# A change to a kernel

A Trainium2 kernel in Tile for eight cores. Each change is traced through the code before it is run; then its result is given, and at the end why.

## The reference

~~~python
import numpy as np
import jax
import jax.numpy as jnp
def _softmax(x, axis=-1):
    return jax.nn.softmax(x, axis=axis)
def _gelu(x):
    return jax.nn.gelu(x, approximate=True)
def _silu(x):
    return jax.nn.silu(x)
def _sigmoid(x):
    return jax.nn.sigmoid(x)
def _layernorm(x, axis=-1, eps=1e-05):
    m = jnp.mean(x, axis=axis, keepdims=True)
    v = jnp.var(x, axis=axis, keepdims=True)
    return (x - m) / jnp.sqrt(v + eps)
def _scatter_add(tgt, idx, src, axis=0):
    return tgt.at[idx].add(src)
def _segment_sum(src, seg, n):
    return jax.ops.segment_sum(src, seg, n)
kernel_name = 'mk_seq_preln_d1_jaxref_r4_2909f6'
def setup_float32(seed: int=0):
    np.random.seed(seed)
    _w = jnp.asarray
    def _L0_attn_setup():
        import jax, jax.numpy as jnp
        import numpy as np
        B, S, D, H = (2, 512, 256, 16)
        HD = D // H
        key = jax.random.key(0)
        k0, k1, k2 = jax.random.split(key, 3)
        return {'x': jax.random.normal(k0, (B, S, D), jnp.float32), 'qkv_w': jax.random.normal(k1, (D, 3 * D), jnp.float32) / np.sqrt(D).astype(np.float32), 'qkv_b': jnp.zeros((3 * D,), jnp.float32), 'out_w': jax.random.normal(k2, (D, D), jnp.float32) / np.sqrt(D).astype(np.float32), 'out_b': jnp.zeros((D,), jnp.float32)}
    _L0_attn_in = _L0_attn_setup()
    def _L0_ffn_setup():
        import jax, jax.numpy as jnp
        import numpy as np
        B, L, D = (2, 256, 256)
        HID, E, K = (512, 8, 2)
        key = jax.random.key(0)
        ks = jax.random.split(key, 4)
        std = 0.02
        return {'x': jax.random.normal(ks[0], (B, L, D), dtype=jnp.float32), 'router_scale': jnp.ones((D,), dtype=jnp.float32), 'router_w': jax.random.normal(ks[1], (D, E), dtype=jnp.float32) * std, 'gating_w': jax.random.normal(ks[2], (E, 2, HID, D), dtype=jnp.float32) * std, 'linear_w': jax.random.normal(ks[3], (E, HID, D), dtype=jnp.float32) * std, 'per_expert_scale': jnp.ones((E,), dtype=jnp.float32)}
    _L0_ffn_in = _L0_ffn_setup()
    _d = {'L0_attn_x': _L0_attn_in['x'], 'L0_attn_qkv_w': _L0_attn_in['qkv_w'], 'L0_attn_qkv_b': _L0_attn_in['qkv_b'], 'L0_attn_out_w': _L0_attn_in['out_w'], 'L0_attn_out_b': _L0_attn_in['out_b'], 'L0_ffn_router_scale': _L0_ffn_in['router_scale'], 'L0_ffn_router_w': _L0_ffn_in['router_w'], 'L0_ffn_gating_w': _L0_ffn_in['gating_w'], 'L0_ffn_linear_w': _L0_ffn_in['linear_w'], 'L0_ffn_per_expert_scale': _L0_ffn_in['per_expert_scale']}
    _x0 = _d['L0_attn_x']
    _d['L0_attn_x'] = jax.random.normal(jax.random.fold_in(jax.random.key(0), 1), (8, 1024, 256), dtype=_x0.dtype)
    del _x0
    return _d
def reference_float32(L0_attn_x, L0_attn_qkv_w, L0_attn_qkv_b, L0_attn_out_w, L0_attn_out_b, L0_ffn_router_scale, L0_ffn_router_w, L0_ffn_gating_w, L0_ffn_linear_w, L0_ffn_per_expert_scale):
    def _L0_attn_ref(x, qkv_w, qkv_b, out_w, out_b):
        import jax, jax.numpy as jnp
        import numpy as np
        B, S, D, H = (2, 512, 256, 16)
        HD = D // H
        b, s, d = x.shape
        h, hd = (H, d // H)
        scale = 1.0 / np.sqrt(hd).astype(np.float32)
        qkv = (x @ qkv_w + qkv_b).reshape(b, s, 3, h, hd)
        q, k, v = (qkv[:, :, 0], qkv[:, :, 1], qkv[:, :, 2])
        logits = jnp.einsum('bqhd,bkhd->bhqk', q, k)
        causal_mask = jnp.triu(jnp.ones((s, s), bool), 1)
        logits = jnp.where(causal_mask, -jnp.inf, logits) * scale
        att = jax.nn.softmax(logits, axis=-1)
        out = jnp.einsum('bhqk,bkhd->bqhd', att, v).reshape(b, s, d)
        return out @ out_w + out_b
    def _L0_ffn_ref(x, router_scale, router_w, gating_w, linear_w, per_expert_scale):
        import jax, jax.numpy as jnp
        import numpy as np
        B, L, D = (2, 256, 256)
        HID, E, K = (512, 8, 2)
        d = x.shape[-1]
        var = jnp.mean(jnp.square(x), axis=-1, keepdims=True)
        r_in = x * jax.lax.rsqrt(var + 1e-06)
        r_in = r_in * jax.lax.rsqrt(jnp.array(d, dtype=r_in.dtype)) * router_scale
        logits = jnp.dot(r_in, router_w).astype(jnp.float32)
        probs = jax.nn.softmax(logits, axis=-1)
        _, top_k_idx = jax.lax.top_k(logits, K)
        indicator = jax.nn.one_hot(top_k_idx, probs.shape[-1], dtype=probs.dtype)
        gate_weights = indicator.sum(axis=-2) * probs
        renorm = jnp.sum(gate_weights, axis=-1, keepdims=True)
        renorm = jnp.where(renorm > 0.0, renorm, 1.0)
        weights = probs / renorm
        top_k_w = jnp.take_along_axis(weights, top_k_idx, axis=-1)
        combine = jnp.einsum('blke,blk->ble', indicator, top_k_w)
        combine = combine * per_expert_scale
        gate0 = jnp.einsum('bld,ehd->bleh', x, gating_w[:, 0])
        gate1 = jnp.einsum('bld,ehd->bleh', x, gating_w[:, 1])
        act = jax.nn.gelu(gate0) * gate1
        out = jnp.einsum('bleh,ehd,ble->bld', act, linear_w, combine)
        return out.astype(x.dtype)
    x = L0_attn_x
    x = x + _L0_attn_ref(_layernorm(x, axis=-1), L0_attn_qkv_w, L0_attn_qkv_b, L0_attn_out_w, L0_attn_out_b)
    x = x + _L0_ffn_ref(_layernorm(x, axis=-1), L0_ffn_router_scale, L0_ffn_router_w, L0_ffn_gating_w, L0_ffn_linear_w, L0_ffn_per_expert_scale)
    return x
_drawn_inputs = setup_float32
def setup_float32(seed=0):
    import zlib
    import numpy as np
    out = dict(_drawn_inputs(seed))
    spreads = {'L0_attn_qkv_b': (0.0, 0.1),
     'L0_attn_out_b': (0.0, 0.1),
     'L0_ffn_router_scale': (1.0, 0.6),
     'L0_ffn_per_expert_scale': (1.0, 0.6)}
    factors = {'L0_ffn_router_w': 3.619, 'L0_ffn_gating_w': 3.128, 'L0_ffn_linear_w': 3.125}
    for name, (base, spread) in spreads.items():
        noise = np.random.default_rng([zlib.crc32(name.encode()), seed]).standard_normal(out[name].shape)
        drawn = base * np.exp(spread * noise) if base else spread * noise
        out[name] = jnp.asarray(drawn.astype(out[name].dtype))
    for name, factor in factors.items():
        out[name] = (out[name] * factor).astype(out[name].dtype)
    return out
def setup_inputs():
    return {k: jnp.asarray(v).astype(jnp.bfloat16) for k, v in setup_float32(0).items()}
def reference(**inputs):
    out = reference_float32(**{k: v.astype(jnp.float32) for k, v in inputs.items()})
    return jax.tree.map(lambda v: v.astype(jnp.bfloat16), out)
~~~

## The kernel

This version passes the check below. Parts that the changes do not touch are left out, as marked.

~~~python
import concourse.bass as bass
import concourse.tile as tile
from concourse import mybir
BF = mybir.dt.bfloat16
HF = mybir.dt.float16
F32 = mybir.dt.float32
I32 = mybir.dt.int32
U32 = mybir.dt.uint32
ALU = mybir.AluOpType
ACT = mybir.ActivationFunctionType
NT = 1024
D = 256
H = 16
HD = 16
E = 8
HID = 512
CH = 256
NCH = NT // CH
C = 128
LAST = NCH - 1
SHIFT = -0.5
SUM_LO = 3.0e-5
SUM_HI = 60000.0
TH_SCALE = 0.5 / (64.0 * 16.0)
FW = 16
def input_shard_spec():
    return {"L0_attn_x": (("core_a", "core_b", "hbm"), None, None)}
def bcast(ap, n):
    return ap.unsqueeze(len(ap.shape)).to_broadcast(list(ap.shape) + [n])
class Buf:
    def __init__(self, name, ring, make):
        self.name, self.ring, self.make = name, ring, make
        self.spare = None
        self.tile = None
        self.writers = []
        self.left = 0
        self.end = 0.0
    def __getitem__(self, k):
        return self.tile[k]
class Ring:
    def __init__(self, n):
        self.n, self.held = n, []
    def free_at(self, k):
        k -= self.n - len(self.held)
        if k <= 0:
            return 0.0
        ends = sorted(b.end for b in self.held if not b.left)
        return ends[k - 1] if len(ends) >= k else None
    def take(self, b):
        if len(self.held) == self.n:
            self.held.remove(min((x for x in self.held if not x.left), key=lambda x: x.end))
        self.held.append(b)
class Task:
    def __init__(self, alts, reads, writes, mode, table, bias, lock):
        self.lock = lock
        self.alts, self.reads, self.writes = alts, reads, writes
        self.mode, self.table, self.bias = mode, table, bias
        self.after = []
        self.succ = []
        self.wait = 0
        self.ready = 0.0
        self.prio = 0.0
class Plan:
    LAT = {"PE": 0.2, "ACT": 0.2, "DVE": 0.1, "POOL": 0.1, "SP": 2.3, "LATE": 0.0}
    def __init__(self):
        self.tasks = []
        self.rings = {}
        self.locks = {}
        self.log = []
        self.slack = 0.7
        self.last_exp, self.over = None, False
        self.warm, self.warm_until = None, 0.0
    def buf(self, pool, shape, dt, name, tag=None, bufs=None, ring=None):
        tag = tag or name
        if tag not in self.rings:
            self.rings[tag] = Ring(ring or bufs or 1)
        kw = {} if bufs is None else {"bufs": bufs}
        return Buf(name, self.rings[tag], lambda: pool.tile(shape, dt, name=name, tag=tag, **kw))
    def task(self, alts, reads=(), writes=(), after=(), order=(), mode=None, table=None, bias=0.0, boost=0.0, lock=None, early=False):
        if lock:
            self.locks[lock] = self.locks.get(lock, 0) + 1
        t = Task(alts, list(reads), list(writes), mode, table, bias, lock)
        deps = {}
        for b in t.reads:
            for w in b.writers:
                if w is not t:
                    deps[id(w)] = w
        for w in after:
            deps[id(w)] = w
        t.boost = boost
        t.early = early
        t.order = {id(w) for w in order if id(w) not in deps}
        for w in order:
            deps[id(w)] = w
        t.after = list(deps.values())
        for w in t.after:
            w.succ.append(t)
        for b in t.writes:
            b.writers.append(t)
        for b in {id(b): b for b in t.reads + t.writes}.values():
            b.left += 1
        self.tasks.append(t)
        return t
    def cost(self, t):
        return min(c for c, _ in t.alts.values())
    def lat(self, t):
        return min(self.LAT[e] for e in t.alts)
    def run(self):
        for t in reversed(self.tasks):
            t.prio = self.cost(t) + t.bias + max([(0.0 if id(t) in s.order else self.lat(t)) + s.prio for s in t.succ], default=0.0)
            t.wait = len(t.after)
        for t in self.tasks:
            t.prio += t.boost
        free = {e: 0.0 for e in self.LAT}
        mode, table, lock = None, None, None
        ready = [t for t in self.tasks if t.wait == 0]
        done = 0
        cols = []
        while ready:
            best = None
            for e in free:
                cands = []
                for t in ready:
                    if e == "ACT" and len(t.alts) > 1 and not t.early and not self.over:
                        continue
                    if e not in t.alts or (e == "ACT" and lock and t.lock != lock):
                        continue
                    s = max(t.ready, free[e])
                    ok = True
                    need = {}
                    for b in t.writes:
                        if b.tile is None:
                            need[b.ring] = need.get(b.ring, 0) + 1
                            f = b.ring.free_at(need[b.ring])
                            if b.spare and self.over:
                                f2 = b.spare[0].free_at(1)
                                if f2 is not None and (f is None or f2 < f):
                                    f = f2
                            if f is None:
                                ok = False
                                break
                            s = max(s, f)
                    if ok:
                        c = t.alts[e][0]
                        if e == "PE" and t.mode != mode:
                            c += 0.11
                        if e == "ACT" and t.table and t.table != table:
                            c += 1.28
                        cands.append((t.prio, -s, c, t))
                if not cands:
                    continue
                cands.sort(key=lambda x: (-x[0], -x[1]))
                pick = cands[0]
                for x in cands[1:]:
                    if -pick[1] <= free[e] + 0.05:
                        break
                    if -x[1] < -pick[1] and -x[1] + x[2] <= -pick[1] + (self.slack if e == "PE" else 0.15):
                        pick = x
                if best is None or (-pick[1], -pick[0]) < (best[0], -best[3].prio):
                    best = (-pick[1], e, pick[2], pick[3])
                elif best[3] is pick[3] and -pick[1] + pick[2] < best[0] + best[2]:
                    best = (-pick[1], e, pick[2], pick[3])
            if best is None:
                raise AssertionError("plan is stuck: " + str([(t.ready, [getattr(b, "name", "") for b in t.writes]) for t in ready]) + str({k: [(b.name, b.left) for b in r.held] for k, r in self.rings.items() if len(r.held) == r.n and any(b.left for b in r.held)}))
            s, e, c, t = best
            if e == "PE":
                n = int((s - free[e] - 0.1) / 0.27)
                recent = sum(k for w, k in cols if w > free[e] - 3.4)
                n = min(n, 8, -int((recent - 3600) // 512))
                if n > 0 and mode is None and self.warm and s < self.warm_until:
                    f = self.warm[0].free_at(1)
                    if f is not None and f <= free[e] + 0.05:
                        self.warm[1](n)
                        cols.append((free[e], 512 * n))
                cols.append((s, 512 if t.mode == 32 else 3000 * c if t.mode == 33 else 1800 * c))
            for b in t.writes:
                if b.tile is None:
                    if b.spare and self.over:
                        f, f2 = b.ring.free_at(1), b.spare[0].free_at(1)
                        if f2 is not None and (f is None or f2 < f):
                            b.ring, b.make = b.spare
                    b.tile = b.make()
                    b.ring.take(b)
            t.alts[e][1]()
            self.log.append((s, e, c, t.writes[0].name if t.writes else "-"))
            end = s + c
            if e != "LATE":
                free[e] = end
            if e == "PE":
                mode = t.mode
            if e == "ACT" and t.table:
                table = t.table
            if t.lock:
                self.locks[t.lock] -= 1
                lock = t.lock if self.locks[t.lock] else None
            for b in {id(b): b for b in t.reads + t.writes}.values():
                b.left -= 1
                b.end = max(b.end, end + 0.1)
            if t is self.last_exp:
                self.over = True
            ready.remove(t)
            done += 1
            for u in t.succ:
                u.wait -= 1
                u.ready = max(u.ready, end + (0.0 if id(t) in u.order else self.LAT[e]))
                if u.wait == 0:
                    ready.append(u)
        assert done == len(self.tasks)
        self.total = max(free.values())
class K:
    def __init__(self, tc, ins, outs):
        self.tc, self.nc, self.ins, self.outs = tc, tc.nc, ins, outs
    def run(self):
        tc = self.tc
        with (
            tc.sbuf_pool(name="const", bufs=1) as self.cp,
            tc.sbuf_pool(name="work", bufs=2) as self.wp,
            tc.psum_pool(name="ps", bufs=3) as self.ps,
            tc.psum_pool(name="pm", bufs=2) as self.pm,
        ):
            with tc.manual_schedule():
                self.program()
    def c(self, shape, dt, name):
        return self.cp.tile(shape, dt, name=name, tag=name)
    def kb(self, shape, dt, name):
        return self.plan.buf(self.cp, shape, dt, name, ring=1)
    def w(self, shape, dt, name, bufs=2):
        return self.plan.buf(self.wp, shape, dt, name, bufs=bufs)
    def m(self, shape, dt, name):
        b = self.plan.buf(self.pm, shape, dt, name, tag="m", ring=2)
        b.spare = (self.plan.rings.setdefault("s", Ring(3)), lambda: self.ps.tile(shape, dt, name=name, tag="s"))
        return b
    def s(self, name):
        return self.plan.buf(self.ps, [128, 2, 512], F32, name, tag="s", ring=3)
    def T(self, eng, cost, fn, reads=(), writes=(), after=(), **kw):
        return self.plan.task({eng: (cost, fn)}, reads, writes, after, **kw)
    def token(self, reads, delay, after=()):
        b = self.plan.buf(None, None, None, f"tok{len(self.plan.tasks)}")
        b.tile = b
        self.T("LATE", delay, lambda: None, reads, [b], after)
        return b
    def evac(self, out, in_, n, reads, writes, act=False, **kw):
        nc = self.nc
        alts = {"DVE": (n / 960 + 0.07, lambda: nc.vector.tensor_copy(out(), in_()))}
        if True:
            alts["ACT"] = (n / 1200 + 0.06, lambda: nc.scalar.copy(out(), in_()))
        return self.plan.task(alts, reads, writes, **kw)
# ... lines 248 to 265 left out
    def keep_clock(self, n):
        nc = self.nc
        d = self.pm.tile([128, 512], F32, name="warm", tag="m")
        for i in range(4 * n):
            nc.tensor.matmul(d[:, i % 4 * 128:(i % 4 + 1) * 128], lhsT=self.ones[:], rhs=self.ones[:], start=True, stop=True)
# ... lines 271 to 327 left out
    def consts(self):
# ... lines 329 to 337 left out
        def mk_stats():
            nc.gpsimd.memset(self.chk[:], 0.0)
            nc.gpsimd.memset(self.okv[:], 0.0)
            nc.gpsimd.memset(self.cnt[:], 0.0)
            lon_i = self.c([128, 8], I32, "lon_i")
            nc.gpsimd.iota(lon_i[:], pattern=[[128, 8]], base=1, channel_multiplier=1)
            nc.gpsimd.tensor_scalar(self.lon[:], lon_i[:], SUM_LO, None, op0=ALU.mult)
        T("POOL", 0.8, mk_stats, [self.xtok[0]], [self.chk, self.okv, self.cnt, self.lon])
        tri = self.kb([128, 128], BF, "tri")
        def mk_tri():
            nc.gpsimd.memset(tri[:], 1.0)
            nc.gpsimd.affine_select(out=tri[:], in_=tri[:], compare_op=ALU.is_gt, fill=0.0,
                                    base=0, pattern=[[1, 128]], channel_multiplier=-1)
# ... lines 351 to 363 left out
        def mk_wr():
            for k in range(2):
                nc.vector.tensor_scalar(wr32[:, k, :], self.rw[:, k, :], self.rsc[:, k:k + 1], 64.0, op0=ALU.mult, op1=ALU.mult)
            nc.vector.tensor_copy(self.wr[:, :, 0, :], wr32[:])
            nc.vector.tensor_tensor(self.wr[:, :, 1, :], wr32[:], self.wr[:, :, 0, :], op=ALU.subtract)
# ... lines 369 to 374 left out
        def mk_pb():
            for k in range(2):
                nc.tensor.matmul(pb[:, 0:D], lhsT=self.qb[:, 4 + k:5 + k], rhs=self.wo[:, k, :], start=(k == 0), stop=(k == 1))
# ... lines 378 to 381 left out
        def split():
            nc.vector.tensor_copy(obh[:], ob32[:])
            nc.vector.tensor_tensor(obl[:], ob32[:], obh[:], op=ALU.subtract)
        T("DVE", 0.6, split, [ob32], [obh, obl])
        pbb = self.m([128, D], F32, "pbb")
        def spread():
            nc.tensor.matmul(pbb[:], lhsT=self.ones[0:1, :], rhs=obh[:], start=True, stop=False)
            nc.tensor.matmul(pbb[:], lhsT=self.ones[0:1, :], rhs=obl[:], start=False, stop=True)
# ... lines 390 to 402 left out
        for t in range(NCH - 1):
            xg = nc.dram_tensor(f"xg{t}", [E * C, D], HF)
            yg = nc.dram_tensor(f"yg{t}", [E * C, D], BF)
# ... lines 406 to 413 left out
        def stats():
            for j in range(2):
                nc.vector.bn_stats(st[:, j, :], xin(j))
            for j in range(2):
                nc.vector.bn_aggr(mv[:, j, :], st[:, j, :])
# ... lines 419 to 421 left out
        def rstd():
            nc.gpsimd.tensor_scalar(ve[:], mv[:, :, 1], 1e-5, None, op0=ALU.add)
            nc.gpsimd.tensor_tensor(rs[:], ve[:], self.mhalf[:, 0:2], op=ALU.pow)
# ... lines 425 to 432 left out
        def norm():
            for j in range(2):
                nc.vector.tensor_scalar(h[:, j, :], xt[:, j, :], mv[:, j, 0:1], rs[:, j:j + 1], op0=ALU.subtract, op1=ALU.mult)
        T("DVE", 0.55, norm, [mv, rs], [h])
        pt = self.m([128, 2, 2, 128], HF, "pt")
        def tr():
            for j in range(2):
                for k in range(2):
                    nc.tensor.transpose(pt[:, k, j, :], h[:, j, k * 128:(k + 1) * 128], self.ident[:])
# ... lines 442 to 450 left out
        def proj(ps, c0):
            for g in range(2):
                for k in range(2):
                    nc.tensor.matmul(ps[:, g, :], lhsT=self.wqkv[:, k, c0 + g * 128:c0 + (g + 1) * 128], rhs=hT[:, k, :], start=(k == 0), stop=(k == 1))
# ... lines 455 to 469 left out
        def vproj():
            for j in range(2):
                for k in range(2):
                    nc.tensor.matmul(pv[:, j, :], lhsT=hT[:, k, j * 128:(j + 1) * 128], rhs=self.wqkv[:, k, 512:768], start=(k == 0), stop=(k == 1))
# ... lines 474 to 479 left out
    def attention(self, t, exps):
# ... lines 481 to 483 left out
        for G in range(2):
            for par in range(2):
# ... lines 486 to 488 left out
                for ci, c in enumerate(cs):
# ... lines 490 to 493 left out
                    def scores(tiles=tiles, c=c, lo=lo, kT=kT, G=G, par=par):
                        for kb in range(2):
                            for s in range(4):
                                r = slice(32 * s, 32 * s + 32)
                                o = slice(0, 256) if kb == 0 else slice(256, 512 - lo)
                                nc.tensor.matmul(tiles[s // 2][:, s % 2, o], lhsT=kT[r, par, G, kb * 128:(kb + 1) * 128],
                                                 rhs=qT[r, G, (lo if kb else 0):256], start=True, stop=True, tile_position=(32 * s, 0))
# ... lines 501 to 503 left out
                    for half in range(2):
# ... lines 505 to 508 left out
                        e = T("ACT", 0.905 if c < t else 0.69,
                              lambda p=p, w=w, s=tiles[half]: nc.scalar.activation(p[:, :, 0:w], s[:, :, 0:w], ACT.Exp, scale=0.25, bias=SHIFT),
                              [tiles[half]], [p], order=hold, table="exp")
                        exps.append(e)
                        if c == t:
                            def mask(p=p):
                                dv = p[:].rearrange("p s (a b) -> p s a b", a=2)[:, :, :, 0:128]
                                nc.gpsimd.affine_select(out=dv, in_=dv, compare_op=ALU.is_ge, fill=0.0, base=0,
                                                        pattern=[[0, 2], [0, 2], [1, 128]], channel_multiplier=-1)
                            T("POOL", 0.64, mask, [p], [p])
                def av(cs=cs, pss=pss, acc=acc, G=G, par=par):
                    ops = [(ci, c, j) for ci, c in enumerate(cs) for j in range(2)]
                    for i, (ci, c, j) in enumerate(ops):
                        q0 = 128 if (c == t and j == 1) else 0
                        for s in range(4):
                            hh = 8 * G + 2 * s + par
                            nc.tensor.matmul(acc[32 * s:32 * s + 32, q0:], lhsT=self.v[c][:, j, hh, :],
                                             rhs=pss[ci][s // 2][:, s % 2, j * 256:j * 256 + 256 - q0],
                                             start=(i == 0), stop=(i == len(ops) - 1), tile_position=(0, 32 * s))
# ... lines 528 to 534 left out
                def tr(ac=ac, pt=pt):
                    for qb in range(2):
                        nc.tensor.transpose(pt[:, qb].rearrange("p s d -> p (s d)"), ac[:, qb * 128:(qb + 1) * 128], self.ident[:])
                T("PE", 0.17, tr, [ac], [pt, at])
                rec = self.w([128, 2, 4], F32, "rec")
                def norm(pt=pt, rec=rec, G=G, par=par):
                    nc.vector.reciprocal(rec[:], pt[:, :, :, HD])
                    av_ = at[:].rearrange("p j (g s a d) -> p j g a s d", g=2, s=4, a=2)[:, :, G, par]
                    nc.vector.tensor_tensor(av_, pt[:, :, :, 0:HD], bcast(rec[:], HD), op=ALU.mult)
                T("DVE", 0.45, norm, [pt], [rec, at])
                def check(rec=rec):
                    tmp = self.wp.tile([128, 2, 4], F32, name="ctmp", tag="ctmp")
                    nc.gpsimd.tensor_tensor(tmp[:], rec[:], bcast(self.lon[:, 2 * t:2 * t + 2], 4), op=ALU.mult)
                    nc.gpsimd.tensor_scalar(tmp[:], tmp[:], 1.0, None, op0=ALU.is_le)
                    nc.gpsimd.tensor_tensor(self.chk[:], self.chk[:], tmp[:], op=ALU.add)
                    nc.gpsimd.tensor_scalar(tmp[:], rec[:], 1.0 / SUM_HI, None, op0=ALU.is_ge)
                    nc.gpsimd.tensor_tensor(self.chk[:], self.chk[:], tmp[:], op=ALU.add)
                T("POOL", 0.4, check, [rec, self.lon, self.chk], [self.chk])
        return at
    def post(self, t, at):
# ... lines 555 to 557 left out
        def tr():
            for j in range(2):
                for k in range(2):
                    nc.tensor.transpose(pt[:, k, j, :], at[:, j, k * 128:(k + 1) * 128], self.ident[:])
# ... lines 562 to 565 left out
        def oproj():
            for j in range(2):
                for k in range(2):
                    nc.tensor.matmul(po[:, j, :], lhsT=aT[:, k, j * 128:(j + 1) * 128], rhs=self.wo[:, k, :], start=(k == 0), stop=(k == 1))
# ... lines 570 to 576 left out
        def norm():
            for j in range(2):
                nc.vector.tensor_scalar(h32[:, j, :], x2[:, j, :], mv[:, j, 0:1], rs[:, j:j + 1], op0=ALU.subtract, op1=ALU.mult)
# ... lines 580 to 582 left out
        def finite():
            tmp = self.wp.tile([128, 2], F32, name="ftmp", tag="ftmp")
            nc.gpsimd.tensor_scalar(tmp[:], mv[:, :, 1], 1.0e30, None, op0=ALU.is_le)
            nc.gpsimd.tensor_tensor(self.okv[:], self.okv[:], tmp[:], op=ALU.add)
        T("POOL", 0.3, finite, [mv, self.okv], [self.okv])
        rr = self.w([128, 2], F32, "rr")
        def rscale():
            nc.gpsimd.tensor_tensor(rr[:], rs[:], rs[:], op=ALU.mult)
            nc.gpsimd.tensor_tensor(rr[:], rr[:], mv[:, :, 1], op=ALU.mult)
            nc.gpsimd.tensor_scalar(rr[:], rr[:], 1e-6, None, op0=ALU.add)
            nc.gpsimd.tensor_tensor(rr[:], rr[:], self.mhalf[:, 0:2], op=ALU.pow)
# ... lines 594 to 598 left out
            def tr16(src=src, p16=p16):
                for j in range(2):
                    for k in range(2):
                        nc.tensor.transpose(p16[:, k, j, :], src[:, j, k * 128:(k + 1) * 128], self.ident[:])
# ... lines 603 to 613 left out
        def prefix():
            nc.tensor.matmul(pc[:, 0, :], lhsT=self.tri[:], rhs=sel[:, 0, :], start=True, stop=tail)
            if not tail:
                nc.tensor.matmul(pc[:, 0, :], lhsT=self.ones[0:1, :], rhs=self.ebr[:], start=False, stop=True)
            nc.tensor.matmul(pc[:, 1, :], lhsT=self.ones[:], rhs=sel[:, 0, :], start=True, stop=False)
            nc.tensor.matmul(pc[:, 1, :], lhsT=self.tri[:], rhs=sel[:, 1, :], start=False, stop=tail)
            if not tail:
                nc.tensor.matmul(pc[:, 1, :], lhsT=self.ones[0:1, :], rhs=self.ebr[:], start=False, stop=True)
            for j in range(2):
                nc.tensor.matmul(pc[:, 2, :], lhsT=self.ones[:], rhs=sel[:, j, :], start=(j == 0), stop=(j == 1))
# ... lines 624 to 630 left out
        def slots():
            tmp = self.wp.tile([128, 2, 2, 8], F32, name="tmp", tag="tmp")
            nc.vector.tensor_tensor(tmp[:], mk[:], pc[:, 0:2].unsqueeze(2).to_broadcast([128, 2, 2, 8]), op=ALU.mult)
            sl = self.wp.tile([128, 4], F32, name="sl", tag="sl")
            nc.vector.tensor_reduce(sl[:].rearrange("p (j w) -> p j w", j=2), tmp[:], axis=mybir.AxisListType.X, op=ALU.add)
            nc.vector.tensor_copy(slot[:], sl[:])
        T("DVE", 0.6, slots, [mk, pc], [slot])
        scat = []
        def scatter(j, w):
            ins_ = nc.gpsimd.indirect_dma_start(
                out=self.xg[t][:, :], out_offset=bass.IndirectOffsetOnAxis(ap=slot[:, 2 * j + w:2 * j + w + 1], axis=0),
                in_=hb[:, j, :], in_offset=None, bounds_check=E * C - 1, oob_is_err=False)
            for prev in scat:
                self.tc.declare_no_dep(ins_.ins, prev.ins, reason="rows of two scatters never coincide")
            scat.append(ins_)
# ... lines 646 to 650 left out
    def logits(self, pl, hT):
        terms = [(k, i, o) for k in range(2) for i, o in ((0, 0), (0, 1), (1, 0))]
        for j in range(2):
            for n, (k, i, o) in enumerate(terms):
                self.nc.tensor.matmul(pl[:, j, :], lhsT=hT[:, i, k, j * 128:(j + 1) * 128], rhs=self.wr[:, k, o, :],
                                      start=(n == 0), stop=(n == len(terms) - 1))
    def top2(self, pl, lg, m8, i8, mk, sel):
        nc = self.nc
        nc.vector.tensor_copy(lg[:], pl[:])
        for j in range(2):
            nc.vector.max(m8[:, j, :], lg[:, j, :])
        for j in range(2):
            nc.vector.max_index(i8[:, j, :], m8[:, j, :], lg[:, j, :])
        i2 = self.wp.tile([128, 2, 2], F32, name="i2", tag="i2")
        nc.vector.tensor_copy(i2[:], i8[:, :, 0:2])
        nc.vector.tensor_tensor(mk[:], self.iota8[:].unsqueeze(1).unsqueeze(1).to_broadcast([128, 2, 2, 8]), bcast(i2[:], 8), op=ALU.is_equal)
        nc.vector.tensor_tensor(sel[:], mk[:, :, 0, :], mk[:, :, 1, :], op=ALU.add)
    def margin(self, dl, m8, rr):
        nc = self.nc
        nc.vector.tensor_tensor(dl[:], m8[:, :, 0], m8[:, :, 1], op=ALU.subtract)
        nc.vector.tensor_tensor(dl[:], dl[:], rr[:], op=ALU.mult)
    def pair_weights(self, wt, th, mk):
        nc = self.nc
        nc.vector.tensor_scalar(wt[:, :, 0], th[:], 0.5, 0.5, op0=ALU.mult, op1=ALU.add)
        nc.vector.tensor_scalar(wt[:, :, 1], th[:], -0.5, 0.5, op0=ALU.mult, op1=ALU.add)
        tmp2 = self.wp.tile([128, 2, 2, 8], F32, name="tmp2", tag="tmp2")
        nc.vector.tensor_tensor(tmp2[:], mk[:], self.pes[:].unsqueeze(1).unsqueeze(1).to_broadcast([128, 2, 2, 8]), op=ALU.mult)
        pe = self.wp.tile([128, 2, 2], F32, name="pe", tag="pe")
        nc.vector.tensor_reduce(pe[:], tmp2[:], axis=mybir.AxisListType.X, op=ALU.add)
        nc.vector.tensor_tensor(wt[:], wt[:], pe[:], op=ALU.mult)
    def comb(self, cb, mk, wt):
        nc = self.nc
        cw = self.wp.tile([128, 2, 2, 8], F32, name="cw", tag="cw")
        nc.vector.tensor_tensor(cw[:], mk[:], bcast(wt[:], 8), op=ALU.mult)
        nc.vector.tensor_tensor(cb[:], cw[:, :, 0, :], cw[:, :, 1, :], op=ALU.add)
    def weights(self, m8, rr, mk):
        nc, T = self.nc, self.T
        dl = self.w([128, 2], F32, "dl")
        T("DVE", 0.3, lambda: self.margin(dl, m8, rr), [m8, rr], [dl])
        th = self.w([128, 2], F32, "th")
        T("ACT", 0.12, lambda: nc.scalar.activation(th[:], dl[:], ACT.Tanh, scale=TH_SCALE), [dl], [th])
        wt = self.w([128, 2, 2], F32, "wt", bufs=3)
        T("DVE", 0.85, lambda: self.pair_weights(wt, th, mk), [th, mk, self.pes], [wt])
        return wt
    def gate(self, xT, pg, e, g):
        for m in range(4):
            for k in range(2):
                self.nc.tensor.matmul(pg[:, m * C:(m + 1) * C], lhsT=self.wg[e][g][:, k, m * 128:(m + 1) * 128],
                                      rhs=xT[:, k, e * C:(e + 1) * C], start=(k == 0), stop=(k == 1))
# ... lines 700 to 722 left out
            def down(e=e, ac=ac, py=py):
                for i in range(2):
                    for m in range(4):
                        nc.tensor.matmul(py[:, i, :], lhsT=ac[:, i, m * C:(m + 1) * C], rhs=self.wl[e + i][:, m, :], start=(m == 0), stop=(m == 3))
# ... lines 727 to 735 left out
            def tr(k=k, pt=pt):
                for b in range(nb):
                    nc.tensor.transpose(pt[:, b, :], xs[:, b, k * 128:(k + 1) * 128], self.ident[:])
# ... lines 739 to 761 left out
    def gather(self, ev, res):
        with self.tc.collective(replica_groups=[list(range(8))], shared_outs=[ev], sems=1) as cc:
            (recv,) = cc.sems
            cc.remote_dma_broadcast_einops(ev, res, remote_sem=recv, repeat="R p f -> S p R f")
            cc.wait_inc(recv, 16, acquire=[ev])
    def store(self, t, j, ev):
        self.nc.sync.dma_start(out=self.outs[0][:, t * CH + j * 128:t * CH + (j + 1) * 128, :].rearrange("r p d -> p r d"),
                               in_=ev[:, :, j * D:(j + 1) * D])
    def send(self, t, res, w=2 * D):
        T = self.T
# ... lines 772 to 774 left out
        if w > 2 * D:
            self.flag = self.kb([1, 1], I32, "flag")
            def flag():
                m = self.wp.tile([1, 1], F32, name="fm", tag="fm")
                self.nc.vector.tensor_reduce(m[:], ev[0:1, :, 2 * D:2 * D + 1].rearrange("p r c -> p (r c)"), axis=mybir.AxisListType.X, op=ALU.max)
                self.nc.vector.tensor_scalar(self.flag[:], m[:], 0.5, None, op0=ALU.is_gt)
# ... lines 781 to 783 left out
    def safe(self):
        nc, tc = self.nc, self.tc
        rv = nc.values_load(self.flag[0:1, 0:1], min_val=0, max_val=1)
        with tc.If(rv > 0):
            for t in range(NCH):
                self.safe_chunk(t)
    def st(self, shape, dt, tag):
        return self.wp.tile(shape, dt, name="z" + tag, tag=tag)
    def sp(self, shape, dt, big=False):
        return (self.ps if big else self.pm).tile(shape, dt, name="zp", tag="s" if big else "m")
    def safe_chunk(self, t):
        nc, st, sp = self.nc, self.st, self.sp
        at = st([128, 2, D], HF, "at")
        for qb in range(2):
            i = 2 * t + qb
            n = 128 * (i + 1)
            for hh in range(H):
# ... lines 801 to 807 left out
                sc = self.wp.tile([128, 1024], F32, name="zsc", tag="xs", bufs=1)
# ... lines 809 to 814 left out
                p = self.wp.tile([128, 1024], HF, name="zpr", tag="p", bufs=14)
# ... lines 816 to 819 left out
                pT = self.wp.tile([128, 8, 128], HF, name="zpt", tag="p", bufs=14)
# ... lines 821 to 831 left out
        aT = self.wp.tile([128, 2, CH], HF, name="zaT", tag="aT", bufs=1)
# ... lines 833 to 851 left out
        h32 = self.wp.tile([128, 2, D], F32, name="zh32", tag="h32", bufs=1)
        hb = st([128, 2, D], HF, "hb")
        hl = self.wp.tile([128, 2, D], HF, name="zhl", tag="hl", bufs=1)
# ... lines 855 to 858 left out
        hT = self.wp.tile([128, 2, 2, CH], HF, name="zhT", tag="rT", bufs=1)
# ... lines 860 to 873 left out
        wt = self.wp.tile([128, 2, 2], F32, name="zwt", tag="wt", bufs=3)
# ... lines 875 to 877 left out
        for e in range(E):
# ... lines 879 to 883 left out
            ge = self.wp.tile([128, 4, CH], BF, name="zge", tag="p", bufs=14)
            nc.scalar.activation(ge[:], pg0[:], ACT.Gelu_apprx_tanh)
            ac = self.wp.tile([128, 4, CH], BF, name="zac", tag="p", bufs=14)
# ... lines 887 to 895 left out
        ev = self.wp.tile([128, 8, 2 * D], BF, name="zev", tag="ev", bufs=2)
# ... lines 897 to 899 left out
    def last(self, t, x2, hb, mk, sel, pc, wt):
        nc, T = self.nc, self.T
        pos = self.w([128, 2, 8], HF, "posl")
        def mkpos():
            far = self.wp.tile([128, 2, 8], F32, name="far", tag="far")
            nc.vector.tensor_scalar(far[:], sel[:], -1024.0, 1024.0, op0=ALU.mult, op1=ALU.add)
            nc.vector.tensor_tensor(pos[:], pc[:, 0:2], far[:], op=ALU.add)
# ... lines 907 to 920 left out
                def gather(q=q, k=k, pg=pg):
                    for j in range(2):
                        nc.tensor.matmul(pg[:], lhsT=hb[:, j, k * 128:(k + 1) * 128],
                                         rhs=oh[:, q, j].rearrange("p e c -> p (e c)"), start=(j == 0), stop=(j == 1))
# ... lines 925 to 935 left out
                def tr(ohw=ohw, pt=pt):
                    for e in range(4):
                        nc.tensor.transpose(pt[:, e, :], ohw[:, e, :], self.ident[:])
# ... lines 939 to 946 left out
            def gate(e, g, pg, xT):
                for m in range(4):
                    for k in range(2):
                        nc.tensor.matmul(pg[:, m * C:(m + 1) * C], lhsT=self.wg[e][g][:, k, m * 128:(m + 1) * 128],
                                         rhs=xT[:, k, e % 4 * C:(e % 4 + 1) * C], start=(k == 0), stop=(k == 1))
# ... lines 952 to 957 left out
            def down(e=e, ac=ac, py=py):
                for m in range(4):
                    nc.tensor.matmul(py[:], lhsT=ac[:, m * C:(m + 1) * C], rhs=self.wl[e][:, m, :], start=(m == 0), stop=(m == 3))
# ... lines 961 to 963 left out
            def back(e=e, ys=ys):
                for j in range(2):
                    nc.tensor.matmul(po2[:, j, 0:D], lhsT=ohT[:, j, e, :], rhs=ys[:], start=(e == 0), stop=(e == E - 1))
# ... lines 967 to 969 left out
        def oks():
            nc.gpsimd.tensor_scalar(ok[:, 0:8], self.chk[:].rearrange("p a b -> p (a b)"), 8.0 * NCH, None, op0=ALU.is_ge)
            nc.gpsimd.tensor_scalar(ok[:, 8:10], self.okv[:], float(NCH), None, op0=ALU.is_ge)
            nc.gpsimd.tensor_scalar(ok[:, 10:18], self.cnt[:], float(C), None, op0=ALU.is_le)
        T("POOL", 0.6, oks, [self.chk, self.okv, self.cnt], [ok])
        bad = self.kb([128, 1], HF, "bad")
        def bads():
            n = self.wp.tile([128, 1], F32, name="nok", tag="nok")
            nc.vector.tensor_reduce(n[:], ok[:], axis=mybir.AxisListType.X, op=ALU.add)
            nc.vector.tensor_scalar(bad[:], n[:], -1.0, 18.0, op0=ALU.mult, op1=ALU.add)
# ... lines 980 to 985 left out
def kernel(tc, ins, outs):
    K(tc, ins, outs).run()
~~~

## The check

Each version is built for the chip and then run in the instruction-level simulator with its race detector on. The run must end, and the outputs must be finite and agree with the reference within bounds. A version can fail by a data race, a semaphore race, a deadlock, NaN or inf, wrong values, a read of memory that it has not written, or a refusal by the build. The simulator fills memory that was never written with NaN and refuses most reads of bytes that still belong to an earlier tile. Tile gives a tile its slot at its first write; tiles of one tag take their slots in the order in which the code first writes them, while other ready work may be reordered; a deadlock over slots is found when the kernel is built. The race detector takes semaphore waits and drains, with what follows from them, as order. Queue order serves between TensorE's matmuls and transposes, except in the row-tile case below; on another engine it does not order a compute instruction's write after an earlier compute instruction's read, whatever the distance. It also counts as data races, when nothing orders them, two engines on one PSUM bank and 32-partition quadrant, reads included; two matmuls from different row tiles of one tiling mode into one bank and quadrant; and two Pool instructions in which different Q7 cores both read or both write the same 16 partitions, the cores being counted from each operand's start partition. A wait on an engine's compute instruction covers its earlier compute instructions. Most reads of SBUF or PSUM bytes last written under another tensor's name are refused, padding included.

## Change 1, to the kernel above

~~~diff
--- before.py
+++ after.py
@@ -18,7 +18,7 @@
 NCH = NT // CH
 C = 128
 LAST = NCH - 1
-SHIFT = -0.5
+SHIFT = -9.0
 SUM_LO = 3.0e-5
 SUM_HI = 60000.0
 TH_SCALE = 0.5 / (64.0 * 16.0)
~~~

### Trace

1. The diff has one hunk. `SHIFT` goes from -0.5 to -9.0. The printed use is the bias of the ACT `Exp` in attention, `ACT.Exp, scale=0.25, bias=SHIFT`, which reads score tiles (tag "s") and writes the `p` tiles. No shape, tag, bank, semaphore or index changes. Values move in `p`, `acc`, `ac`, `rec`, `chk`, and possibly in `flag`.

2. Is the softmax still the same function? Every probability is multiplied by e^-8.5. `norm` computes `reciprocal(pt[..., HD])` and multiplies `pt[..., 0:HD]` by it, so numerator and sum carry the same factor, which cancels. The remaining issues are range, rounding and the guard.

3. Range at the top: the old bias gave e^(l-0.5) and the new one gives e^(l-9). Sums shrink, so the `SUM_HI` = 60000 test becomes easier. No overflow can arise from this edit.

4. Range at the bottom: layernormed rows times `qkv_w`/sqrt(256) give q and k of about unit spread. A dot product over 16 has spread near 4, and times 0.25 gives l near N(0,1). A typical probability is e^-9 = 1.23e-4. The fp16 normal minimum is 6.1e-5 and the subnormal step is 6e-8. At l = -3, e^-12 = 6.1e-6, which is about 100 steps, so rounding is near 0.5 percent. For long rows these terms weigh little. At l = -3.5 the value is 3.7e-6, still nonzero.

5. Can a sum become 0, so that the reciprocal is inf and 0*inf is NaN? Row 0 has one key, its own. Over 8 batches and 16 heads that makes 128 draws, and the lowest is expected near l = -2.5 to -3, giving about 1e-5 to 6e-6. These are subnormal but nonzero. The Trainium skill's page "ScalarE: Activation LUTs" gives FP32 internal compute, and it does not say that an fp16 output flushes subnormals. A zero would require such a flush, which nothing printed shows.

6. Does the guard fire? `lon` is `SUM_LO` times (128*i + partition + 1), so row 0 has 3.0e-5. `check` computes `rec*lon` and tests `is_le` 1, which requires sum >= 3e-5 * rows. For row 0, e^(l-9) >= 3e-5 requires l >= -10.414 + 9 = -1.41. The chance of l below that is about 8 percent, so of 128 draws about ten fail. With the old shift the bound was l >= -9.9, which never failed. Row 1 needs a mean e^l of 0.243 over two keys and sometimes fails as well. Later rows average about 1.65 * 1.23e-4 = 2.0e-4, well above 3e-5. The guard almost surely fires.

7. What does firing do? `chk` gathers two tests for each of four (G, par) in each of four chunks, 32 at most. `oks` demands `8.0 * NCH` = 32, so one miss gives ok = 0 in that column. `bads` computes 18 - n = 1 or more. `flag` takes the max over `ev[0:1, :, 2 * D:2 * D + 1]`, the column of all eight ranks, and compares it with 0.5. How `bad` reaches that column is in lines left out. The intent is that every core reads the same flag and takes the same branch, so a collective inside the branch would be entered by all or by none.

8. What happens in the branch? `with tc.If(rv > 0)` runs `safe_chunk(t)` for t = 0 to 3, recomputing attention one head at a time: an fp32 `zsc` of [128,1024], fp16 `zpr`, transposes into `zpt`, dense experts over all E, then `zev`. Whether its exponent uses a row maximum or `SHIFT` is in left-out lines. Under either, the factor cancels and step 4 bounds the rounding.

9. Could the branch deadlock or lack space? The block is built in both versions and its build does not depend on `SHIFT`. Tags "p" with 14 bufs, "xs", "aT" and "ev" are unchanged. Only its execution is new. Length: 8 query blocks times 16 heads is 128 small attention passes, plus 4 chunks of 8 dense experts; long, but finite.

10. Could the newly executed part race? Its tiles come from the same pools, and Tile makes the semaphores from tracked accesses. The output rows are written twice, first by the fast `store` and then by the safe one; both target `self.outs[0]`, which Tile tracks. The only printed `declare_no_dep` concerns two scatters whose rows differ, and the shift leaves those slots distinct. No printed line leaves a pair unordered.

11. Does the fast path, before the branch, stay bounded? Its attention output differs by rounding, subnormal rounding included. Routing may flip on a near tie, but slots are bounded by `bounds_check=E * C - 1`, and the count test remains.

12. Weighing: the shift cancels in the ratio, while the low-sum guard fires on row 0 and sends all cores through the safe recompute. The riskiest access is that branch's second write of the outputs; `with tc.If(rv > 0)` under Tile's tracking closes it as far as printed lines show. Both paths should give correct values, so the forecast is a pass, with residual risk in the unprinted parts of `safe_chunk`.

Verdict before the run: it passes the check (chance of passing: 73 in 100).

### Result

The version passed the check.

## Why change 1 passed

A near version produced NaN or inf:

~~~text
concourse.bass_interp.WorkerFailure: Worker process crashed during simulation: 1 (exit code 1), 2 (exit code 1), 3 (exit code 1), 4 (exit code 1), 5 (exit code 1), 6 (exit code 1), 7 (exit code 1), 8 (exit code 1)
Worker 1 raised bass_rust.NonfiniteError: p_355 has 9163 nonfinite elements, 13.98162841796875%
(The other workers' errors are in this exception's `raised`, and on stderr.)
~~~

From that version to this one:

~~~diff
--- before.py
+++ after.py
@@ -19,5 +19,5 @@
 C = 128
 LAST = NCH - 1
-SHIFT = 10.0
+SHIFT = -9.0
 SUM_LO = 3.0e-5
 SUM_HI = 60000.0
~~~

Code: attention uses a fixed `SHIFT`, with no row maximum on the fast path. `norm` multiplies `pt[:, :, :, 0:HD]` by the reciprocal of `pt[:, :, :, HD]`, so e^SHIFT cancels, provided that the numbers stay in range between `Exp` and the division.

The near version's message pins the upper end. If `p` is fp16, whose maximum is 65504 (its declaration is left out), e^(l + 10) overflows for l above 11.09 - 10 = 1.09. About 13.8 percent of unit-normal scores lie there, and the message reports 13.98 percent nonfinite elements in `p_355`. The run stops there; a later `If` cannot rescue it. With -9.0, overflow would need l above 20.09.

The lower end is the risk this version takes. e^(l - 9) rounds to zero in fp16 only near l = -8.33, far below the expected scores, so a one-key row should keep a nonzero sum. A typical value, 1.23e-4, is still a normal fp16 number.

Low sums are caught by `rec * lon <= 1`. In the first row this demands l of at least -1.41, so about 8 percent of its 128 batch and head pairs should miss. `flag` then likely selects `safe_chunk`. The pass does not say which path gave the final output, and nothing about the chip was run.

The trace in hindsight. The forecast was right. Steps 2, 4 and 5 decided it: the factor cancels and the sums do not reach zero. Step 6's guard arithmetic recounts correctly: the bound is -1.41 and about ten of 128 draws miss. Steps 8 and 10 rested on left-out lines of `safe_chunk`, its exponent and its second write of the outputs. The pass settles that no flush of subnormals harmed the result in the simulator, and that whichever path ran was finite, ordered and close enough. It does not show that the branch was taken; that remains likely from step 6.

To carry over. When the constant shift of a softmax without a row maximum changes, compute the score at which the exponential overflows its storage dtype and the score at which it rounds to zero, then work out which rows the sum guard will send to the fallback.
